# Two-layer decoder: line and linear attention, cross attention, routed expert layers

A Trainium2 kernel in raw Bass, and a series of changes to it. Each change is traced through the code, then its result is given.

`decoder` runs two layers over 16 batches of 112 tokens, with the running activations held in the SBUF tensor `g.x`. Each phase (line or linear attention, cross queries, cross attention, routing, experts, combine) opens one block with a stream for each engine that it uses, and counted semaphores order the producers and consumers of each buffer. `steps` peels the first `lead` and last `tail` steps and loops over the rest, and engines work on different batches at once; in `line_attention` the scores of a batch come two steps after its projections. `cross_attention` scores the next batch while it finishes the current one, and `route` picks two experts per token in layer 0 and one in layer 1. Every phase ends in `close`, which clears its semaphores and places an all-engine barrier.

## The inputs

The reference program's inputs, by name, type and shape:

~~~text
x: float32 [16, 112, 256]
ctx_512: float32 [16, 375, 128]
L0_attn_W1_q: float32 [64, 256]
L0_attn_W2_q: float32 [64, 256]
L0_attn_W1_k: float32 [64, 256]
L0_attn_W2_k: float32 [64, 256]
L0_attn_W_v: float32 [256, 256]
L0_attn_b_v: float32 [256]
L0_attn_W_out: float32 [256, 256]
L0_attn_b_out: float32 [256]
L0_xattn_Wq: float32 [256, 256]
L0_xattn_bq: float32 [256]
L0_xattn_Wk: float32 [128, 256]
L0_xattn_bk: float32 [256]
L0_xattn_Wv: float32 [128, 256]
L0_xattn_bv: float32 [256]
L0_xattn_Wo: float32 [256, 256]
L0_xattn_bo: float32 [256]
L0_ffn_Wr: float32 [256, 8]
L0_ffn_br: float32 [8]
L0_ffn_W1: float32 [8, 256, 1024]
L0_ffn_b1: float32 [8, 1024]
L0_ffn_W2: float32 [8, 1024, 256]
L0_ffn_b2: float32 [8, 256]
L1_attn_Wq: float32 [256, 256]
L1_attn_Wk: float32 [256, 256]
L1_attn_Wv: float32 [256, 256]
L1_attn_Wg: float32 [256, 256]
L1_attn_Wo: float32 [256, 256]
L1_attn_lepe_w: float32 [256, 1, 5]
L1_attn_lepe_b: float32 [256]
L1_xattn_Wq: float32 [256, 256]
L1_xattn_Wkv: float32 [512, 128]
L1_xattn_Wo: float32 [256, 256]
L1_ffn_router_W: float32 [256, 8]
L1_ffn_router_b: float32 [8]
L1_ffn_W1: float32 [8, 256, 1024]
L1_ffn_b1: float32 [8, 1024]
L1_ffn_W2: float32 [8, 1024, 256]
L1_ffn_b2: float32 [8, 256]
~~~

## The kernel

This version passes the check below. Parts that the changes do not touch are left out, as marked.

~~~python
from contextlib import ExitStack
from types import SimpleNamespace
import numpy as np
import concourse.bass as bass
from concourse import mybir
F32 = mybir.dt.float32
BF16 = mybir.dt.bfloat16
I32 = mybir.dt.int32
ALU = mybir.AluOpType
ACT = mybir.ActivationFunctionType
AX = mybir.AxisListType.X
NB, S, D = 16, 112, 256
NT = NB * S
CL, CD, CT = 375, 128, 125
NC3 = CL // CT
H, HD = 16, 16
P = 128
NE, FF = 8, 1024
FJ = FF // P
LN_EPS = 1e-5
PLUCKER_SCALE = 6.0 ** -0.5
CROSS_SCALE = HD ** -0.5
MH, MD = 8, 32
TAPS = 5
SLOTS = 128
W_ROW = 2 * FF + FJ + FJ * D
Q_PARTS = (0, 0, 1, 1, 0, 2)
K_PARTS = (0, 1, 0, 1, 2, 0)
KROWS = 16 * len(Q_PARTS)
KMAX = KROWS + 3
def expert_tiles(top):
    return (top * NT + NE * (SLOTS - 1)) // SLOTS
class Phase:
    def __init__(self, nc, name):
        self.nc, self.name, self.ctx, self.sems = nc, name, ExitStack(), []
    def sb(self, name, shape, dt=F32):
        return self.ctx.enter_context(self.nc.sbuf_tensor(f"{self.name}_{name}", shape, dt))
    def ps(self, name, shape, dt=F32):
        return self.ctx.enter_context(self.nc.psum_tensor(f"{self.name}_ps_{name}", shape, dt))
    def sem(self, *names):
        made = [self.nc.alloc_semaphore(f"{self.name}_{n}") for n in names]
        self.sems += made
        return made if len(made) > 1 else made[0]
    def close(self):
        self.nc.clear_and_free_semaphores(self.sems)
        self.nc.all_engine_barrier()
        self.ctx.close()
def reused(eng, sem, n):
    if not isinstance(n, int) or n > 0:
        eng.wait_ge(sem, n)
def live(t, lag):
    return not isinstance(t, int) or 0 <= t - lag < NB
def upto(n):
    return min(n, NB) if isinstance(n, int) else n
def steps(eng, total, lead, tail, unroll, body):
    for t in range(lead):
        body(t, t % unroll)
    with eng.Fori(lead // unroll, (total - tail) // unroll) as i:
        for u in range(unroll):
            body(unroll * i + u, u)
    for t in range(total - tail, total):
        body(t, t % unroll)
def persistent(nc, ctx):
    def sb(name, shape, dt=F32):
        return ctx.enter_context(nc.sbuf_tensor(name, shape, dt))
    g = SimpleNamespace()
    g.x = sb("x", [S, NB, D])
    g.mv = sb("mv", [S, NB, 2])
    g.rstd = sb("rstd", [S, NB])
    g.x_new = sb("x_new", [S, D])
    g.x_stats = sb("x_stats", [S, 6])
    g.x_mv = sb("x_mv", [S, 2])
    g.nhalf = sb("nhalf", [S, 2 * NB])
    g.ident = sb("ident", [P, P])
    g.identb = sb("identb", [P, P], BF16)
    g.ones = sb("ones", [P, P])
    g.w_l0 = sb("w_l0", [P, 2, 512])
    g.wo_l0 = sb("wo_l0", [P, 2, D])
# ... lines 79 to 96 left out
def row_scales(pool, g, s_rstd):
    pool.tensor_scalar(g.rstd[:, :], g.mv[:, :, 1], LN_EPS, None, ALU.add).then_inc(s_rstd, 1)
    pool.wait_ge(s_rstd, 1)
    pool.tensor_tensor(g.rstd[:, :], g.rstd[:, :], g.nhalf[:, 0:NB], ALU.pow).then_inc(s_rstd, 1)
# ... lines 101 to 103 left out
def add_to_x(dve, g, ps, b, s_x):
    xb = g.x[:, bass.ds(b, 1), :]
    new, stats, mv = g.x_new[:, :], g.x_stats[:, :], g.x_mv[:, :]
    dve.tensor_tensor(new, xb, ps, ALU.add).then_inc(s_x, 1)
    dve.wait_ge(s_x, 5 * b + 1)
    dve.bn_stats(stats, new).then_inc(s_x, 1)
    dve.wait_ge(s_x, 5 * b + 2)
    dve.tensor_scalar(xb, new, 1.0, None, ALU.mult).then_inc(s_x, 1)
    dve.bn_aggr(mv, stats).then_inc(s_x, 1)
    dve.wait_ge(s_x, 5 * b + 4)
# ... lines 114 to 141 left out
        def _(pool):
            pool.memset(g.ident[:, :], 0.0).then_inc(s_pool, 1)
            pool.memset(g.ones[:, :], 1.0).then_inc(s_pool, 1)
            pool.memset(g.nhalf[:, :], -0.5)
            pool.wait_ge(s_pool, 1)
            pool.affine_select(g.ident[:, :], g.ident[:, :], [[-1, P]], ALU.not_equal, 1.0, base=0,
                               channel_multiplier=1).then_inc(s_pool, 1)
        @block.vector
        def _(dve):
            dve.wait_ge(s_x, 16)
            for b in range(NB):
                dve.bn_stats(st[:, b, :], g.x[:, b, :]).then_inc(s_dve, 1)
            for b in range(NB):
                dve.wait_ge(s_dve, b + 1)
                dve.bn_aggr(g.mv[:, b, :], st[:, b, :])
            dve.wait_ge(s_w, 16 * 19)
            dve.tensor_scalar(g.wq_x[:, :, :, :].rearrange("p l c n -> p (l c n)"),
                              g.wq_x[:, :, :, :].rearrange("p l c n -> p (l c n)"), CROSS_SCALE, None, ALU.mult)
            dve.tensor_scalar(g.bq_x[:, :], g.bq_x[:, :], CROSS_SCALE, None, ALU.mult)
            dve.wait_ge(s_pool, 3)
            dve.tensor_copy(g.identb[:, :], g.ident[:, :])
    ph.close()
def context_prep(nc, g, A, k_dram, v_dram):
# ... lines 165 to 179 left out
    NOUT = 3
    with nc.Block() as block:
        @block.gpsimd
        def _(pool):
            def body(b, u):
                reused(pool, transposed, b - 1)
                pool.dma_start(cin[:, u], A["ctx"][bass.ds(b, 1)].rearrange("o (c p) d -> p (o c) d", p=CT)) \
                    .then_inc(ctx_in[u], 16)
            steps(pool, NB, 2, 0, 2, body)
        @block.sync
        def _(sp):
            def body(b, u):
                for l in range(2):
                    sp.wait_ge(part2, 2 * b + l + 1)
                    sp.dma_start(k_dram[l, bass.ds(b, 1)].rearrange("o i (m p) t -> p (o i m) t", p=P),
                                 kp[:, u, l].rearrange("p i m t -> p (i m) t")).then_inc(stored[u], 16)
                sp.wait_ge(v_copied, 3 * b + 3)
                sp.dma_start(v_dram[:, bass.ds(b, 1)].rearrange("l o p n -> p (l o) n"),
                             vo[:, u].rearrange("p l c h e -> p l (c h e)")).then_inc(stored[u], 16)
            steps(sp, NB, 0, 0, 2, body)
            for u in range(2):
                sp.wait_ge(stored[u], 16 * NOUT * (NB // 2))
# ... lines 202 to 237 left out
        def _(act):
            act.wait_ge(ones_set, 1)
            def body(b, u, stores=None):
                act.wait_ge(transposed, b + 1)
                act.activation(cT[:, u, :], pT[u][:, 0:CL], ACT.Copy).then_inc(ctx_t, 1)
                if stores is not None:
                    act.wait_ge(stored[u], stores)
                for l in range(2):
                    for m in range(2):
# ... lines 247 to 250 left out
                        else:
                            act.activation(kp[:, u, l, 0, m, :], pK[2 + m][:, 0:CL], ACT.Copy).then_inc(part0, 1)
                for c in range(NC3):
                    act.wait_ge(v_made, 3 * b + c + 1)
# ... lines 255 to 268 left out
        def _(dve):
            dve.memset(vo[:, :, :, :, :, HD:HD + 1].rearrange("p u l c h e -> p (u l c h) e"), 1.0).then_inc(ones_set, 1)
            def body(b, u):
                for l in range(2):
                    reused(dve, part2, 2 * b - 1 + l)
                    for m in range(2):
                        dve.wait_ge(part0, 4 * b + 2 * l + m + 1)
                        bias = g.bk_x[:, m:m + 1] if l == 0 else 0.0
                        dve.scalar_tensor_tensor(r[:, l, m, :], pK[2 * l + m][:, 0:CL], bias, kp[:, u, l, 0, m, :],
                                                 ALU.add, ALU.subtract).then_inc(left, 1)
                for l in range(2):
                    dve.wait_ge(part1, 2 * b + l + 1)
                    dve.tensor_tensor(kp[:, u, l, 2], r[:, l], kp[:, u, l, 1], ALU.subtract).then_inc(part2, 1)
            steps(dve, NB, 2, 0, 2, body)
    ph.close()
def line_attention(nc, g):
# ... lines 285 to 301 left out
    mask = ph.sb("mask", [S, 4, S])
    rs = ph.sb("rs", [S, H])
    ao = ph.sb("ao", [S, D])
    aoT = ph.sb("aoT", [P, 2, S])
    warm = ph.sb("warm", [S, 1])
    b0, b1, b2, b3 = [ph.ps(f"b{i}", [P, 512]) for i in range(4)]
    bs = [ph.ps(f"s{j}", [P, 512]) for j in range(4)]
    O = b0[0:S, 0:H * (HD + 1)].rearrange("q (h e) -> q h e", h=H)
    rstd, x_normed, x_turned, x_t, projected = ph.sem("rstd", "xnormed", "xturned", "x_t", "projected")
    points, v_copied, products, chain = ph.sem("points", "v_copied", "products", "chain")
    inv_done, q_ready, k_ready = ph.sem("inv", "q_ready", "k_ready")
    q_turned, k_turned, q_t, k_t = ph.sem("q_turned", "k_turned", "q_t", "k_t")
    scored, exped, squared, masked, valued = ph.sem("scored", "exped", "squared", "masked", "valued")
    sums, normed, o_turned, o_t, out_made, x_added = ph.sem("sums", "normed", "o_turned", "o_t", "out_made", "x_added")
    set_v, set_p, mask_set = ph.sem("set_v", "set_p", "mask_set")
    T = NB + 3
    with nc.Block() as block:
        @block.tensor
        def _(pe):
            def body(t, u):
                if live(t, 3):
                    b = t - 3
                    pe.wait_ge(normed, b + 1)
                    pe.wait_ge(q_t, upto(b + 2))
                    for c in range(2):
# ... lines 327 to 349 left out
                if live(t, 2):
# ... lines 351 to 354 left out
                    for j in range(4):
                        for c in range(4):
                            last = pe.matmul(bs[j][0:S, c * S:(c + 1) * S], lkT[32 * j:32 * j + 32, c, :],
                                             lqT[32 * j:32 * j + 32, c, :], start=True, stop=True)
                        last.then_inc(scored, 1)
                if live(t, 1):
                    b = t - 1
# ... lines 362 to 373 left out
                if live(t, 2):
                    b = t - 2
                    reused(pe, x_t, t + 1 if live(t, 0) else 0)
                    for j in range(4):
                        pe.wait_ge(masked, 4 * b + j + 1)
                        for c in range(4):
                            h = 4 * c + j
                            last = pe.matmul(b0[0:S, h * (HD + 1):(h + 1) * (HD + 1)], e[j][:, c, :],
                                             v[:, bass.ds(b, 1), h, :], start=True, stop=True)
                    last.then_inc(valued, 1)
            pe.wait_ge(set_v, 2)
            pe.wait_ge(set_p, 2)
            steps(pe, T, 3, 4, 1, body)
        @block.scalar
        def _(act):
            def body(t, u):
# ... lines 390 to 394 left out
                    act.activation(xT[:, :, :].rearrange("p c t -> p (c t)"), b0[:, 0:2 * S], ACT.Copy).then_inc(x_t, 1)
                    act.wait_ge(projected, t + 1)
                    reused(act, products, 4 * t)
                    made = b1[0:S, 0:D].rearrange("t (r n i) -> t r n i", r=2, i=4)
                    act.activation(pts[:, :, :, 0:4], made, ACT.Copy)
                    act.activation(pts[:, :, :, 4:6], made[:, :, :, 1:3], ACT.Copy).then_inc(points, 1)
                    act.activation(v[:, bass.ds(t, 1), :, 0:HD], b1[0:S, D:2 * D].rearrange("t (o h e) -> t o h e", o=1, h=H),
                                   ACT.Copy).then_inc(v_copied, 1)
                if live(t, 2):
                    b = t - 2
                    for j in range(4):
                        act.wait_ge(scored, 4 * b + j + 1)
                        reused(act, valued, b)
                        act.activation(e[j][:, :, :].rearrange("k c q -> k (c q)"), bs[j][0:S, 0:4 * S], ACT.Exp,
                                       scale=PLUCKER_SCALE / 2).then_inc(exped, 1)
                    for j in range(4):
                        act.wait_ge(exped, 4 * b + j + 1)
                        act.activation(e[j][:, :, :], e[j][:, :, :], ACT.Square).then_inc(squared, 1)
                if live(t, 1):
                    act.wait_ge(q_turned, t - 1 + 1)
                    act.activation(lqT[:, :, :].rearrange("p c t -> p (c t)"), b2[:, 0:4 * S], ACT.Copy).then_inc(q_t, 1)
            act.activation(warm[:, :], g.mv[:, 0, 0:1], ACT.Exp)
            steps(act, T, 3, 4, 1, body)
        @block.vector
        def _(dve):
            dve.memset(v[:, :, :, HD:HD + 1].rearrange("t b h e -> t (b h) e"), 1.0).then_inc(set_v, 1)
            dve.memset(lq[:, :, :], 0.0).then_inc(set_v, 1)
            def body(t, u):
                if live(t, 3):
                    b = t - 3
                    dve.wait_ge(valued, b + 1)
                    dve.reciprocal(rs[:, :], O[:, :, HD]).then_inc(sums, 1)
                    dve.wait_ge(sums, b + 1)
                    dve.tensor_tensor(ao[:, :].rearrange("q (h e) -> q h e", h=H), O[:, :, 0:HD],
                                      rs[:, :].unsqueeze(2).to_broadcast([S, H, HD]), ALU.mult).then_inc(normed, 1)
                    dve.wait_ge(out_made, b + 1)
                    add_to_x(dve, g, b3[0:S, 0:D], b, x_added)
                if live(t, 2):
                    b = t - 2
                    for j in range(4):
                        dve.wait_ge(squared, 4 * b + j + 1)
                        dve.tensor_tensor(e[j][:, :, :], e[j][:, :, :], mask[:, :, :], ALU.mult).then_inc(masked, 1)
                if live(t, 1):
                    dve.wait_ge(k_turned, t - 1 + 1)
                    dve.tensor_copy(lkT[:, :, :].rearrange("p c t -> p (c t)"), b3[:, 0:4 * S]).then_inc(k_t, 1)
                if live(t, 0):
                    dve.wait_ge(points, t + 1)
                    p1, p2 = pts[:, 0], pts[:, 1]
                    first = [S, C2, 3]
                    dve.tensor_tensor(m1[:, :, 0:3], p1[:, :, 0:1].to_broadcast(first), p2[:, :, 1:4], ALU.mult).then_inc(products, 1)
                    dve.tensor_tensor(m1[:, :, 3:6], p1[:, :, 2:5], p2[:, :, 3:6], ALU.mult).then_inc(products, 1)
                    dve.tensor_tensor(m2[:, :, 0:3], p2[:, :, 0:1].to_broadcast(first), p1[:, :, 1:4], ALU.mult).then_inc(products, 1)
                    dve.tensor_tensor(m2[:, :, 3:6], p1[:, :, 3:6], p2[:, :, 2:5], ALU.mult).then_inc(products, 1)
# ... lines 448 to 451 left out
                    dve.wait_ge(chain, 4 * t + 2)
                    dve.tensor_reduce(ss[:, :], sq[:, :, :], AX, ALU.add).then_inc(chain, 1)
                    dve.wait_ge(chain, 4 * t + 3)
                    dve.tensor_scalar(ss[:, :], ss[:, :], 1e-24, None, ALU.max).then_inc(chain, 1)
                if not isinstance(t, int) or t + 1 < NB:
                    reused(dve, x_turned, t + 1)
# ... lines 458 to 472 left out
        def _(pool):
            row_scales(pool, g, rstd)
            pool.memset(lk[:, :, :], 0.0).then_inc(set_p, 1)
            pool.memset(mask[:, :, :], 1.0).then_inc(mask_set, 1)
            pool.wait_ge(mask_set, 1)
            pool.affine_select(mask[:, :, :], mask[:, :, :], [[0, 4], [1, S]], ALU.is_ge, 0.0, base=0,
                               channel_multiplier=-1).then_inc(set_p, 1)
            def body(t, u):
                pool.wait_ge(chain, 4 * t + 4)
                pool.tensor_tensor(inv[:, :], ss[:, :], g.nhalf[:, :], ALU.pow).then_inc(inv_done, 1)
            steps(pool, NB, 1, 1, 1, body)
    ph.close()
def cross_queries(nc, g, layer, q_dram, qpack, kpack):
    ph = Phase(nc, f"xq{layer}")
    G, GT = NB // 4, 4 * S
# ... lines 488 to 495 left out
    with nc.Block() as block:
# ... lines 497 to 534 left out
        def _(dve):
            dve.wait_ge(rstd, 2)
            def body(i, u):
                for n in range(4):
                    reused(dve, x_turned, 4 * i + n - 1)
                    layer_norm(dve, g, xn[:, n % 2:n % 2 + 1, :], 4 * i + n).then_inc(x_normed, 1)
                for m in range(2):
                    dve.wait_ge(part0, 2 * i + m + 1)
                    bias = g.bq_x[:, m:m + 1] if layer == 0 else 0.0
                    dve.scalar_tensor_tensor(r[:, m, :], bq[m][:, 0:GT], bias, qp[:, 0, m, :],
                                             ALU.add, ALU.subtract).then_inc(left, 1)
                dve.wait_ge(part1, i + 1)
                dve.tensor_tensor(qp[:, 2], r[:, :, :], qp[:, 1], ALU.subtract).then_inc(part2, 1)
            steps(dve, G, 1, 0, 1, body)
        @block.gpsimd
        def _(pool):
            row_scales(pool, g, rstd)
            pool.wait_ge(rstd, 2)
            pool.memset(kpack[KROWS:KMAX, :, :, :], 1.0).then_inc(ones_set, 1)
        @block.sync
        def _(sp):
            def body(i, u):
                sp.wait_ge(part2, i + 1)
                for n in range(3):
                    sp.dma_start(q_dram[n, :, bass.ds(i * GT, GT)].rearrange("(m p) t -> p m t", p=P), qp[:, n]) \
                        .then_inc(stored, 16)
                sp.wait_ge(stored, 48 * (i + 1))
                for n, part in enumerate(Q_PARTS):
                    sp.dma_start(qpack[16 * n:16 * n + 16, :, bass.ds(i * GT, GT)],
                                 q_dram[part, :, bass.ds(i * GT, GT)].rearrange("(h d) t -> d h t", d=HD)).then_inc(packed, 16)
            for i in range(G):
                body(i, 0)
            sp.wait_ge(packed, 16 * len(Q_PARTS) * G)
    ph.close()
def cross_attention(nc, g, layer, k_dram, v_dram, qpack, kpack):
    ph = Phase(nc, f"xa{layer}")
    PAIRS = H // 2
    VW = NC3 * H * (HD + 1)
# ... lines 573 to 581 left out
    aoT = ph.sb("aoT", [P, 2, S])
    warm = ph.sb("warm", [S, 1])
    bsc = [ph.ps(f"s{u}", [P, 512]) for u in range(2)]
    bp = [ph.ps(f"p{u}", [P, 2, 512]) for u in range(2)]
    bo = ph.ps("o", [P, 512])
    bm = ph.ps("m", [P, 512])
    O = bo[0:S, 0:H * (HD + 1)].rearrange("q (h e) -> q h e", h=H)
    k_in = ph.sem("k0", "k1", "k2")
    scored, maxed, chain, nm_turned, nm_t, nm_in = ph.sem("scored", "maxed", "chain", "nm_turned", "nm_t", "nm_in")
    shifted, exped, valued, sums, normed = ph.sem("shifted", "exped", "valued", "sums", "normed")
    o_turned, o_t, out_made, x_added, padded = ph.sem("o_turned", "o_t", "out_made", "x_added", "padded")
    LOADS = 16 * (len(K_PARTS) + 1)
    with nc.Block() as block:
        @block.sync
        def _(sp):
            def load(b, slot):
                for n, part in enumerate(K_PARTS):
                    sp.dma_start(kpack[16 * n:16 * n + 16, slot:slot + 1, :, :],
                                 k_dram[layer, bass.ds(b, 1), part].rearrange("o (h d) t -> d o h t", d=HD)).then_inc(k_in[slot], 16)
                sp.dma_start(vb[:, slot].rearrange("p c h e -> p (c h e)"),
                             v_dram[layer, bass.ds(b, 1)].rearrange("o p n -> (o p) n")).then_inc(k_in[slot], 16)
            def shift_rows(b):
                sp.wait_ge(nm_t, b + 1)
                for j in range(3):
                    sp.dma_start(qpack[KROWS + j:KROWS + j + 1, :, bass.ds(b * S, S)], nmT[H * j:H * j + H, :]) \
                        .then_inc(nm_in, 16)
            for b in range(3):
                load(b, b)
            shift_rows(0)
            def body(b, u):
                if not isinstance(b, int) or b + 1 < NB:
                    shift_rows(b + 1)
                if not isinstance(b, int) or b + 3 < NB:
                    sp.wait_ge(valued, PAIRS * (b + 1))
                    load(b + 3, u)
            steps(sp, NB, 0, 4, 3, body)
        @block.tensor
        def _(pe):
            def score(b, slot, h):
                reused(pe, maxed, H * b + h - 1)
                pe.matmul(bsc[h % 2][0:S, 0:CL], qpack[0:KROWS, h, bass.ds(b * S, S)], kpack[0:KROWS, slot, h, :],
                          start=True, stop=True).then_inc(scored, 1)
            def wait_k(b, slot, loads):
                pe.wait_ge(k_in[slot], LOADS * loads)
            def shift_turn(b):
                pe.wait_ge(chain, 5 * b + 5)
                reused(pe, x_added, 5 * (b - 1))
                pe.transpose(bm[:, :].bitcast(BF16)[:, 0:S], nmp[:, :, :].rearrange("t j h -> t (j h)"),
                             g.identb[0:S, 0:S]).then_inc(nm_turned, 1)
            def shifted_scores(b, slot, q):
                reused(pe, exped, PAIRS * b + q - 1)
                for i in range(2):
# ... lines 634 to 637 left out
                last.then_inc(shifted, 1)
            def values(b, slot, q):
                pe.wait_ge(exped, PAIRS * b + q + 1)
                if q == 0:
                    reused(pe, normed, b)
                for i in range(2):
                    h = 2 * q + i
                    for c in range(NC3):
                        last = pe.matmul(bo[0:S, h * (HD + 1):(h + 1) * (HD + 1)], p[q % 2][:, i, c * S:(c + 1) * S],
                                         vb[:, slot, c, h, :], start=(c == 0), stop=(c == NC3 - 1))
                last.then_inc(valued, 1)
            def out_turn(b):
                pe.wait_ge(normed, b + 1)
# ... lines 651 to 657 left out
                    last = pe.matmul(bm[0:S, 0:D], aoT[:, c, :], g.wo_x[:, layer, c, :], start=(c == 0),
                                     stop=(c == 1 and layer == 1))
                if layer == 0:
                    last = pe.matmul(bm[0:S, 0:D], g.ones[0:1, 0:S], g.rows[0:1, 3, :], start=False, stop=True)
                last.then_inc(out_made, 1)
            def body(b, slot, loads):
                first = isinstance(b, int) and b == 0
                more = not isinstance(b, int) or b + 1 < NB
                pe.wait_ge(nm_in, 48 * (b + 1))
                if more:
                    wait_k(b + 1, (slot + 1) % 3, loads)
                for q in range(PAIRS):
                    if more and q < 4:
                        for h in range(4 * q, 4 * q + 4):
                            score(b + 1, (slot + 1) % 3, h)
                    shifted_scores(b, slot, q)
                    if q > 0:
                        values(b, slot, q - 1)
                    if q == 1 and not first:
                        out_turn(b - 1)
                    if q == 3 and not first:
                        out_product(b - 1)
                    if q == 5 and more:
                        shift_turn(b + 1)
                values(b, slot, PAIRS - 1)
            pe.wait_ge(padded, 1)
            wait_k(0, 0, 1)
            for h in range(H):
                score(0, 0, h)
# ... lines 687 to 696 left out
        def _(act):
# ... lines 698 to 703 left out
            def exps(b, q):
                act.wait_ge(shifted, PAIRS * b + q + 1)
                reused(act, valued, PAIRS * b + q - 1)
                act.activation(p[q % 2][:, :, :], bp[q % 2][0:CT, :, 0:NC3 * S], ACT.Exp).then_inc(exped, 1)
            def body(b, u):
                for q in range(PAIRS):
                    exps(b, q)
                    if q == 1 and not (isinstance(b, int) and b == 0):
                        out_copy(b - 1)
                    if q == 5 and (not isinstance(b, int) or b + 1 < NB):
                        shift_copy(b + 1)
# ... lines 715 to 719 left out
        def _(dve):
            def maxima(b, h0, h1):
                for h in range(h0, h1):
                    dve.wait_ge(scored, H * b + h + 1)
                    dve.tensor_reduce(mx[:, h:h + 1], bsc[h % 2][0:S, 0:CL], AX, ALU.max).then_inc(maxed, 1)
            def shift_parts(b):
                dve.wait_ge(maxed, H * b + H)
                dve.tensor_scalar(nm[:, :], mx[:, :], -1.0, None, ALU.mult).then_inc(chain, 1)
                dve.wait_ge(chain, 5 * b + 1)
                dve.tensor_copy(nmp[:, 0, :], nm[:, :]).then_inc(chain, 1)
# ... lines 730 to 735 left out
            def normalise(b):
                dve.wait_ge(valued, PAIRS * (b + 1))
                dve.reciprocal(rs[:, :], O[:, :, HD]).then_inc(sums, 1)
                dve.wait_ge(sums, b + 1)
                dve.tensor_tensor(ao[:, :].rearrange("q (h e) -> q h e", h=H), O[:, :, 0:HD],
# ... lines 741 to 744 left out
            def body(b, u):
                first = isinstance(b, int) and b == 0
                more = not isinstance(b, int) or b + 1 < NB
                if not first:
                    normalise(b - 1)
                if more:
                    maxima(b + 1, 0, H)
                if not first:
                    finish(b - 1)
                if more:
                    shift_parts(b + 1)
# ... lines 756 to 762 left out
def linear_attention(nc, g):
    ph = Phase(nc, "lin")
    PAD = TAPS // 2
# ... lines 766 to 790 left out
    T = NB + 3
    def rows(ap):
        return ap.rearrange("p c t -> p (c t)")
    with nc.Block() as block:
# ... lines 795 to 885 left out
        def _(dve):
# ... lines 887 to 894 left out
            def body(t, u):
# ... lines 896 to 919 left out
                if live(t, 2):
# ... lines 921 to 934 left out
                    dve.wait_ge(g_copied, b + 1)
                    dve.tensor_tensor(rows(o1[:, :, :]), rows(o1[:, :, :]), rows(conv[:, :, :]), ALU.add).then_inc(added, 1)
                    dve.wait_ge(added, b + 1)
                    reused(dve, out_made, b)
# ... lines 939 to 942 left out
        def _(pool):
# ... lines 944 to 952 left out
            def body(t, u):
                if live(t, 0):
                    pool.wait_ge(roped, 3 * t + 3)
                    reused(pool, q_turned, t)
                    pool.tensor_tensor(qk[:, :], t1[:, :], t2[:, :], ALU.add).then_inc(qk_done, 1)
                if live(t, 2):
                    b = t - 2
                    pool.wait_ge(inverted, b + 1)
                    reused(pool, gated, b)
                    pool.tensor_tensor(rows(o1[:, :, :]), rows(num[:, :, :]), rows(den[:, :, :]), ALU.mult) \
                        .then_inc(divided, 1)
            steps(pool, T, 3, 4, 1, body)
    ph.close()
def route(nc, g, layer, top, xn_dram, wrow, xrow_tile):
    ph = Phase(nc, f"rt{layer}")
    NTILE = expert_tiles(top)
    MT = NT // SLOTS
    BE = NB * NE
# ... lines 971 to 1009 left out
    with nc.Block() as block:
        @block.tensor
        def _(pe):
            def body(b, u):
                pe.wait_ge(x_normed, b + 1)
                reused(pe, x_t, b)
                for c in range(2):
                    last = pe.transpose(bt[:, c * S:(c + 1) * S], xn[:, bass.ds(b, 1), c * P:(c + 1) * P], g.ident[0:S, 0:S])
                last.then_inc(x_turned, 1)
                pe.wait_ge(x_t, b + 1)
                col = bl[0:S, bass.ds(b * NE, NE)]
                for c in range(2):
                    pe.matmul(col, xT[:, c, :], g.wr[:, layer, c, :], start=(c == 0), stop=False)
                pe.matmul(col, g.ones[0:1, 0:S], g.br[0:1, layer, :], start=False, stop=True).then_inc(logits, 1)
# ... lines 1024 to 1037 left out
                    i = k * NB + b
                    last = pe.matmul(bt[:, 0:2 * NTILE], at_place[:, i, :], token[:, i, :, :].rearrange("t r m -> t (r m)"),
                                     start=(i == 0), stop=(i == top * NB - 1))
            last.then_inc(located, 1)
        @block.scalar
        def _(act):
            for b in range(NB):
                act.wait_ge(x_turned, b + 1)
                reused(act, logits, b)
                act.activation(xT[:, :, :].rearrange("p c t -> p (c t)"), bt[:, 0:2 * S], ACT.Copy).then_inc(x_t, 1)
            if top == 2:
                act.wait_ge(expd, 1)
                act.activation(ex[:, :], dl[:, :], ACT.Tanh, scale=0.5).then_inc(expd, 1)
            else:
                act.wait_ge(expd, 1)
                act.activation(exps[:, :, :], tmp[:, :, :], ACT.Exp).then_inc(expd, 1)
            act.wait_ge(w_turned, 1)
            for n in range(4):
                act.activation(g.wtT[:, n * 4 * S:(n + 1) * 4 * S], bw[n][0:NE, 0:4 * S], ACT.Copy)
        @block.vector
        def _(dve):
            dve.wait_ge(rstd, 2)
            for b in range(NB):
                layer_norm(dve, g, xn[:, b:b + 1, :], b).then_inc(x_normed, 1)
            done = [0]
            def link(ins):
                done[0] += 1
                ins.then_inc(chain, 1)
                dve.wait_ge(chain, done[0])
            def over_e(ap):
                return ap.unsqueeze(2).to_broadcast([S, NB, NE])
# ... lines 1069 to 1074 left out
            link(dve.tensor_reduce(i1[:, :], cand[:, :, :], AX, ALU.min))
            link(dve.tensor_tensor(oh1[:, :, :], em8[:, :, :], over_e(i1[:, :]), ALU.is_equal))
            if top == 2:
                link(dve.scalar_tensor_tensor(lg2[:, :, :], oh1[:, :, :], -3e38, lg[:, :, :], ALU.mult, ALU.add))
                link(dve.tensor_reduce(m2[:, :], lg2[:, :, :], AX, ALU.max))
                link(dve.tensor_tensor(eq[:, :, :], lg2[:, :, :], over_e(m2[:, :]), ALU.is_equal))
                link(dve.tensor_tensor(cand[:, :, :], eq[:, :, :], em8[:, :, :], ALU.mult))
                link(dve.tensor_reduce(i2[:, :], cand[:, :, :], AX, ALU.min))
                link(dve.tensor_tensor(oh2[:, :, :], em8[:, :, :], over_e(i2[:, :]), ALU.is_equal))
                dve.tensor_tensor(one_hot_sum[:, :, :], oh1[:, :, :], oh2[:, :, :], ALU.add).then_inc(chosen, 1)
                dve.tensor_tensor(dl[:, :], m2[:, :], m1[:, :], ALU.subtract).then_inc(expd, 1)
                dve.wait_ge(expd, 2)
                dve.tensor_scalar(g.wtop[:, 0, :], ex[:, :], -0.5, 0.5, ALU.mult, ALU.add)
                link(dve.tensor_scalar(g.wtop[:, 1, :], ex[:, :], 0.5, 0.5, ALU.mult, ALU.add))
                link(dve.tensor_tensor(wt[:, :, :], oh1[:, :, :], over_e(g.wtop[:, 0, :]), ALU.mult))
                link(dve.tensor_tensor(tmp[:, :, :], oh2[:, :, :], over_e(g.wtop[:, 1, :]), ALU.mult))
                dve.tensor_tensor(wt[:, :, :], wt[:, :, :], tmp[:, :, :], ALU.add).then_inc(weighed, 1)
            else:
                dve.tensor_copy(one_hot_sum[:, :, :], oh1[:, :, :]).then_inc(chosen, 1)
                dve.tensor_tensor(tmp[:, :, :], lg[:, :, :], over_e(m1[:, :]), ALU.subtract).then_inc(expd, 1)
                dve.wait_ge(expd, 2)
                link(dve.tensor_reduce(sm[:, :], exps[:, :, :], AX, ALU.add))
                link(dve.reciprocal(g.wtop[:, 0, :], sm[:, :]))
                dve.tensor_tensor(wt[:, :, :], oh1[:, :, :], over_e(g.wtop[:, 0, :]), ALU.mult).then_inc(weighed, 1)
            dve.wait_ge(counted, 1)
            link(dve.memset(cum[:, 0, :], 0.0))
# ... lines 1101 to 1159 left out
        def _(sp):
            for b in range(0, NB, 4):
                sp.wait_ge(x_normed, b + 4)
                sp.dma_start(xn_dram.rearrange("(b t) d -> t b d", t=S)[:, b:b + 4, :], xn[:, b:b + 4, :]).then_inc(stored, 16)
            sp.wait_ge(stored, 16 * (NB // 4))
    ph.close()
def experts(nc, g, layer, top, w_dram, xn_dram, y_dram, wrow, xrow_tile):
    ph = Phase(nc, f"ex{layer}")
    NTILE = expert_tiles(top)
    NW = 4
# ... lines 1170 to 1184 left out
    TAIL = NTILE % NW
    def bias(slot, j):
        return w[:, slot, 2 * FF + j:2 * FF + j + 1]
    with nc.Block() as block:
        @block.gpsimd
        def _(pool):
            def pick(m, slot):
                pool.tensor_copy(now[:, slot, 0:1], xrow_tile[:, bass.ds(m, 1)])
                pool.tensor_copy(now[:, slot, 1:2], wrow[:, bass.ds(m, 1)]).then_inc(picked, 1)
            def gather(m, slot):
                pool.wait_ge(picked, m + 1)
                pick(m + 1, (slot + 1) % NW)
                pool.indirect_dma_start(xg[:, slot, :], None, xn_dram, bass.IndirectOffsetOnAxis(ap=now[:, slot, 0:1], axis=0)) \
                    .then_inc(x_in[slot], 16)
                pool.indirect_dma_start(w[:, slot, :], None, w_dram, bass.IndirectOffsetOnAxis(ap=now[:, slot, 1:2], axis=0)) \
                    .then_inc(w_in[slot], 16)
            pick(0, 0)
            for m in range(2):
                gather(m, m)
            def body(m, u):
                if not isinstance(m, int) or m + 2 < NTILE:
                    reused(pool, y_made, m)
                    gather(m + 2, (u + 2) % NW)
            steps(pool, NTILE, 0, TAIL if TAIL >= 2 else TAIL + NW, NW, body)
# ... lines 1209 to 1247 left out
        def _(act):
            def body(m, u):
                act.wait_ge(x_turned, m + 1)
                reused(act, h_made, 4 * m)
                act.activation(xT[:, :, :].rearrange("p c t -> p (c t)"), bt[:, 0:2 * SLOTS], ACT.Copy).then_inc(x_t, 1)
                for k in (0, 2):
                    act.wait_ge(h_made, 4 * m + k + 1)
                    for i in range(2):
                        last = act.activation(hT[:, u % 2, 2 * k + i, :], bh[k][:, i * SLOTS:(i + 1) * SLOTS], ACT.Relu,
                                              bias=bias(u, 2 * k + i))
                    last.then_inc(h_act, 1)
            steps(act, NTILE, 0, TAIL, NW, body)
        @block.vector
        def _(dve):
            def body(m, u):
                for k in (1, 3):
                    dve.wait_ge(h_made, 4 * m + k + 1)
                    for i in range(2):
                        last = dve.tensor_scalar(hT[:, u % 2, 2 * k + i, :], bh[k][:, i * SLOTS:(i + 1) * SLOTS],
                                                 bias(u, 2 * k + i), 0.0, ALU.add, ALU.max)
                    last.then_inc(h_dve, 1)
# ... lines 1269 to 1287 left out
        def _(sp):
            def body(m, u):
                sp.wait_ge(y_copied, m + 1)
                sp.dma_start(y_dram[bass.ds(m * SLOTS, SLOTS), :], y[:, u % 2, :]).then_inc(stored[u % 2], 16)
            steps(sp, NTILE, 0, TAIL, NW, body)
            for u in range(2):
                sp.wait_ge(stored[u], 16 * ((NTILE - u + 1) // 2))
    ph.close()
def combine(nc, g, layer, top, y_dram, out):
    ph = Phase(nc, f"cb{layer}")
    yg = ph.sb("yg", [S, 4, top, D])
# ... lines 1299 to 1303 left out
    with nc.Block() as block:
        @block.gpsimd
        def _(pool):
            def pick(b, u):
                pool.tensor_copy(now[:, u, :], g.yrow[:, 0:top, bass.ds(b, 1)].rearrange("t k o -> t (k o)")).then_inc(picked, 1)
            def body(b, u):
                pool.wait_ge(picked, b + 1)
                reused(pool, x_added, 5 * (b - 2))
                if not isinstance(b, int) or b + 1 < NB:
                    pick(b + 1, (u + 1) % 4)
                for k in range(top):
                    pool.indirect_dma_start(yg[:, u, k, :], None, y_dram,
                                            bass.IndirectOffsetOnAxis(ap=now[:, u, k:k + 1], axis=0)).then_inc(y_in[u], 16)
            pick(0, 0)
            steps(pool, NB, 4, 4, 4, body)
        @block.tensor
        def _(pe):
            for b in range(NB):
                reused(pe, weighed, b - 1)
                pe.matmul(bb[b % 2][0:S, 0:D], g.wtT[:, b * S:(b + 1) * S], g.b2[:, layer, :], start=True, stop=True).then_inc(biased, 1)
        @block.vector
        def _(dve):
            def body(b, u, loads):
                dve.wait_ge(biased, b + 1)
                dve.wait_ge(y_in[u], 16 * top * loads)
                reused(dve, x_added, 5 * (b - 1) + 1)
                dve.scalar_tensor_tensor(sum0[:, :], yg[:, u, 0, :], g.wtop[:, 0, bass.ds(b, 1)], bb[u % 2][0:S, 0:D],
                                         ALU.mult, ALU.add).then_inc(weighed, 1)
                dve.wait_ge(weighed, b + 1)
                if top == 2:
                    dve.scalar_tensor_tensor(sum0[:, :], yg[:, u, 1, :], g.wtop[:, 1, bass.ds(b, 1)], sum0[:, :],
                                             ALU.mult, ALU.add).then_inc(second, 1)
                    dve.wait_ge(second, b + 1)
                add_to_x(dve, g, sum0[:, :], b, x_added)
            for u in range(4):
                body(u, u, 1)
            with dve.Fori(1, NB // 4) as i:
                for u in range(4):
                    body(4 * i + u, u, i + 1)
        @block.sync
        def _(sp):
            if out is not None:
                with sp.Fori(0, NB) as b:
                    sp.wait_ge(x_added, 5 * b + 3)
                    sp.dma_start(out[bass.ds(b, 1)].rearrange("o t d -> t o d"), g.x[:, bass.ds(b, 1), :]).then_inc(stored, 16)
                sp.wait_ge(stored, 16 * NB)
    ph.close()
def decoder(nc, A, out):
    k_dram = nc.dram_tensor("k_parts", (2, NB, 3, D, CL), BF16, kind="Internal").ap()
    v_dram = nc.dram_tensor("v_ones", (2, NB, CT, NC3 * H * (HD + 1)), F32, kind="Internal").ap()
    q_dram = nc.dram_tensor("q_parts", (2, 3, D, NT), BF16, kind="Internal").ap()
    xn_dram = [nc.dram_tensor(f"xn{l}", (NT, D), F32, kind="Internal").ap() for l in range(2)]
    y_dram = [nc.dram_tensor(f"ys{l}", (expert_tiles(2 - l) * SLOTS, D), F32, kind="Internal").ap() for l in range(2)]
    with ExitStack() as ctx:
        g = persistent(nc, ctx)
        load_constants(nc, g, A)
        context_prep(nc, g, A, k_dram, v_dram)
        for layer in range(2):
            top = 2 - layer
            (line_attention, linear_attention)[layer](nc, g)
            with nc.sbuf_tensor(f"qpack{layer}", [KMAX, H, NT], BF16) as qpack, \
                    nc.sbuf_tensor(f"kpack{layer}", [KMAX, 3, H, CL], BF16) as kpack:
                cross_queries(nc, g, layer, q_dram[layer], qpack, kpack)
                cross_attention(nc, g, layer, k_dram, v_dram, qpack, kpack)
            n = expert_tiles(top)
            with nc.sbuf_tensor(f"wrow{layer}", [P, n + 1], I32) as wrow, \
                    nc.sbuf_tensor(f"xrow{layer}", [P, n + 1], I32) as xrow:
                route(nc, g, layer, top, xn_dram[layer], wrow, xrow)
                experts(nc, g, layer, top, A[f"experts{layer}"], xn_dram[layer], y_dram[layer], wrow, xrow)
            combine(nc, g, layer, top, y_dram[layer], out if layer == 1 else None)
def rope_tables():
    inv = np.float32(1.0) / np.float32(10000.0) ** (np.arange(0, MD, 2, dtype=np.float32) / np.float32(MD))
    freqs = np.arange(S, dtype=np.float32)[:, None] * inv.astype(np.float32)[None, :]
    emb = np.concatenate([freqs, freqs], axis=-1).astype(np.float64)
    sign = np.concatenate([-np.ones(MD // 2), np.ones(MD // 2)])
    return np.stack([np.tile(np.cos(emb), (1, MH)), np.tile(np.sin(emb) * sign, (1, MH))]).astype(np.float32)
def layout(i):
    a = {k: np.asarray(v) for k, v in i.items()}
    out = {"x": a["x"], "ctx": a["ctx_512"]}
    out["w_l0"] = np.concatenate([a[f"L0_attn_{n}"].T for n in ("W1_q", "W1_k", "W2_q", "W2_k", "W_v")], axis=1)
    out["wo_l0"] = a["L0_attn_W_out"].T
    out["wq_x"] = np.stack([a["L0_xattn_Wq"], a["L1_xattn_Wq"].T])
# ... lines 1386 to 1404 left out
def kernel(**inputs):
# ... lines 1406 to 1409 left out
    for name, a in layout(inputs).items():
        arrays[f"in_{name}"] = a
        args[name] = nc.dram_tensor(f"in_{name}", a.shape, mybir.dt.from_np(a.dtype), kind="ExternalInput").ap()
    out = nc.dram_tensor("out_x", (NB, S, D), F32, kind="ExternalOutput").ap()
# ... lines 1414 to 1417 left out
~~~

## The check

Each version is built for the chip and then run in the instruction-level simulator with its race detector on. The run must end, and the outputs must be finite and agree with the reference within bounds. A version can fail by a data race (a PSUM bank conflict among them), a semaphore race, a deadlock, NaN or inf, wrong values, a read of memory that it has not written, or a refusal by the build. The simulator fills memory that was never written with NaN and refuses most reads of bytes that still belong to an earlier tile.

## Change 1, to the kernel above

This one passes the check and is taken as given; a later change starts from it.

~~~diff
--- before.py
+++ after.py
@@ -1348,7 +1348,7 @@
                     sp.dma_start(out[bass.ds(b, 1)].rearrange("o t d -> t o d"), g.x[:, bass.ds(b, 1), :]).then_inc(stored, 16)
                 sp.wait_ge(stored, 16 * NB)
     ph.close()
-def decoder(nc, A, out):
+def decoder(nc, A, out, stop=99):
     k_dram = nc.dram_tensor("k_parts", (2, NB, 3, D, CL), BF16, kind="Internal").ap()
     v_dram = nc.dram_tensor("v_ones", (2, NB, CT, NC3 * H * (HD + 1)), F32, kind="Internal").ap()
     q_dram = nc.dram_tensor("q_parts", (2, 3, D, NT), BF16, kind="Internal").ap()
~~~

## Change 2, on top of change 1

This one passes the check and is taken as given; a later change starts from it.

~~~diff
--- before.py
+++ after.py
@@ -1,5 +1,4 @@
 from contextlib import ExitStack
-from types import SimpleNamespace
 import numpy as np
 import concourse.bass as bass
 from concourse import mybir
@@ -60,10 +59,12 @@
             body(unroll * i + u, u)
     for t in range(total - tail, total):
         body(t, t % unroll)
+class Kept:
+    pass
 def persistent(nc, ctx):
     def sb(name, shape, dt=F32):
         return ctx.enter_context(nc.sbuf_tensor(name, shape, dt))
-    g = SimpleNamespace()
+    g = Kept()
     g.x = sb("x", [S, NB, D])
     g.mv = sb("mv", [S, NB, 2])
     g.rstd = sb("rstd", [S, NB])
@@ -591,6 +592,7 @@
     shifted, exped, valued, sums, normed = ph.sem("shifted", "exped", "valued", "sums", "normed")
     o_turned, o_t, out_made, x_added, padded = ph.sem("o_turned", "o_t", "out_made", "x_added", "padded")
     LOADS = 16 * (len(K_PARTS) + 1)
+    SCORE_AT = [((0, 1), (2,)), ((3, 4), (5, 6)), ((7, 8), (9, 10)), ((11, 12), (13,)), ((14, 15), ())]
     with nc.Block() as block:
         @block.sync
         def _(sp):
@@ -1360,17 +1362,27 @@
         context_prep(nc, g, A, k_dram, v_dram)
         for layer in range(2):
             top = 2 - layer
-            (line_attention, linear_attention)[layer](nc, g)
-            with nc.sbuf_tensor(f"qpack{layer}", [KMAX, H, NT], BF16) as qpack, \
-                    nc.sbuf_tensor(f"kpack{layer}", [KMAX, 3, H, CL], BF16) as kpack:
-                cross_queries(nc, g, layer, q_dram[layer], qpack, kpack)
-                cross_attention(nc, g, layer, k_dram, v_dram, qpack, kpack)
-            n = expert_tiles(top)
-            with nc.sbuf_tensor(f"wrow{layer}", [P, n + 1], I32) as wrow, \
-                    nc.sbuf_tensor(f"xrow{layer}", [P, n + 1], I32) as xrow:
-                route(nc, g, layer, top, xn_dram[layer], wrow, xrow)
-                experts(nc, g, layer, top, A[f"experts{layer}"], xn_dram[layer], y_dram[layer], wrow, xrow)
-            combine(nc, g, layer, top, y_dram[layer], out if layer == 1 else None)
+            if stop > 3 * layer:
+                (line_attention, linear_attention)[layer](nc, g)
+            if stop > 3 * layer + 1:
+                with nc.sbuf_tensor(f"qpack{layer}", [KMAX, H, NT], BF16) as qpack, \
+                        nc.sbuf_tensor(f"kpack{layer}", [KMAX, 3, H, CL], BF16) as kpack:
+                    cross_queries(nc, g, layer, q_dram[layer], qpack, kpack)
+                    cross_attention(nc, g, layer, k_dram, v_dram, qpack, kpack)
+            if stop > 3 * layer + 2:
+                n = expert_tiles(top)
+                with nc.sbuf_tensor(f"wrow{layer}", [P, n + 1], I32) as wrow, \
+                        nc.sbuf_tensor(f"xrow{layer}", [P, n + 1], I32) as xrow:
+                    route(nc, g, layer, top, xn_dram[layer], wrow, xrow)
+                    experts(nc, g, layer, top, A[f"experts{layer}"], xn_dram[layer], y_dram[layer], wrow, xrow)
+                combine(nc, g, layer, top, y_dram[layer], out if layer == 1 else None)
+        if stop < 6:
+            done = nc.alloc_semaphore("dbg")
+            with nc.Block() as block:
+                @block.sync
+                def _(sp):
+                    sp.dma_start(out.rearrange("b t d -> t b d"), g.x[:, :, :]).then_inc(done, 16)
+                    sp.wait_ge(done, 16)
 def rope_tables():
     inv = np.float32(1.0) / np.float32(10000.0) ** (np.arange(0, MD, 2, dtype=np.float32) / np.float32(MD))
     freqs = np.arange(S, dtype=np.float32)[:, None] * inv.astype(np.float32)[None, :]
~~~

## Change 3, to the kernel above

~~~diff
--- before.py
+++ after.py
@@ -1084,8 +1084,9 @@
                 dve.tensor_tensor(one_hot_sum[:, :, :], oh1[:, :, :], oh2[:, :, :], ALU.add).then_inc(chosen, 1)
                 dve.tensor_tensor(dl[:, :], m2[:, :], m1[:, :], ALU.subtract).then_inc(expd, 1)
                 dve.wait_ge(expd, 2)
-                dve.tensor_scalar(g.wtop[:, 0, :], ex[:, :], -0.5, 0.5, ALU.mult, ALU.add)
-                link(dve.tensor_scalar(g.wtop[:, 1, :], ex[:, :], 0.5, 0.5, ALU.mult, ALU.add))
+                link(dve.tensor_scalar(sm[:, :], ex[:, :], 1.0, None, ALU.add))
+                link(dve.reciprocal(g.wtop[:, 0, :], sm[:, :]))
+                link(dve.tensor_tensor(g.wtop[:, 1, :], ex[:, :], g.wtop[:, 0, :], ALU.mult))
                 link(dve.tensor_tensor(wt[:, :, :], oh1[:, :, :], over_e(g.wtop[:, 0, :]), ALU.mult))
                 link(dve.tensor_tensor(tmp[:, :, :], oh2[:, :, :], over_e(g.wtop[:, 1, :]), ALU.mult))
                 dve.tensor_tensor(wt[:, :, :], wt[:, :, :], tmp[:, :, :], ALU.add).then_inc(weighed, 1)
~~~

The change computes `g.wtop` for the top-two case of `route` as the reciprocal of `ex` plus one and that reciprocal times `ex`, through `sm`. Two things are to be checked: whether `sm` is allocated, free and ordered by `link` at each of its uses when `top` is 2, and whether the function that the scalar engine stores in `ex` is the one these formulas require.

`sm` is not new to `route`: the `else:` branch fills it with `dve.tensor_reduce(sm[:, :], exps[:, :, :], AX, ALU.add)`, one value per token and batch, the shape of `dl`. Only one branch is built for a given `top`. Each new line stands in `link`, which raises `chain` and waits for `done[0]`, so the reciprocal reads a finished `sm` and the product a finished `g.wtop[:, 0, :]`. This place holds.

With d for `dl`, the softmax weights are 1/(1+e^d) and e^d/(1+e^d). The new lines compute 1/(1+`ex`) and `ex`/(1+`ex`), so `ex` must be e^d. The scalar engine's line is still `act.activation(ex[:, :], dl[:, :], ACT.Tanh, scale=0.5)`.

At d = -1, `ex` is -0.462 and `sm` 0.538, so the weights are 1.859 and -0.859 where 0.731 and 0.269 belong. At d = 0 they are 1 and 0. `combine` scales the expert rows of layer 0 by these, and `g.x` carries the wrong sums to the output.

Verdict: it gives wrong values.

Result: the version gave wrong values.

~~~text
output 0 (16, 112, 256): relative error 1.077e+00 (under 2e-2 is asked for); farthest at (12, 19, 245): -103.31475830078125 for -43362.24609375
~~~

## Change 4, on top of change 2

~~~diff
--- before.py
+++ after.py
@@ -669,10 +669,13 @@
                 if more:
                     wait_k(b + 1, (slot + 1) % 3, loads)
                 for q in range(PAIRS):
-                    if more and q < 4:
-                        for h in range(4 * q, 4 * q + 4):
+                    if more and q < 5:
+                        for h in SCORE_AT[q][0]:
                             score(b + 1, (slot + 1) % 3, h)
                     shifted_scores(b, slot, q)
+                    if more and q < 5:
+                        for h in SCORE_AT[q][1]:
+                            score(b + 1, (slot + 1) % 3, h)
                     if q > 0:
                         values(b, slot, q - 1)
                     if q == 1 and not first:
~~~

The change spreads the `score` calls for the next batch over five steps of `q`, before and after `shifted_scores`, as `SCORE_AT` lists them. Two things are to be checked: whether `SCORE_AT` issues each head once, in the order that the counts of `scored` and `maxed` assume, and whether the tensor engine's waits in the new order can all be met by the vector and scalar engines.

`SCORE_AT` lists heads 0, 1 and 2; 3 to 6; 7 to 10; 11 to 13; 14 and 15: sixteen heads, each once, ascending, in five entries for `q` from 0 to 4. So head `h` of batch `b + 1` still raises `scored` to `H * (b + 1) + h + 1`, the count `maxima` awaits. The `maxed` wait in `score` still means that head `h - 2`, the last holder of `bsc[h % 2]`, has been reduced.

On the vector engine only `normalise(b - 1)` stands before `maxima(b + 1, 0, H)`. It waits for `valued` at 8b, which the tensor engine raised at the end of its previous batch, so each head is reduced once scored. `finish(b - 1)` and `shift_parts(b + 1)` now wait for head 15, issued at `q` = 4. The tensor engine asks for their counts, `chain` at 5(b+1)+5 and `x_added` at 5b, in `shift_turn(b + 1)` at `q == 5`, after that head.

On the scalar engine `exps` waits for `shifted` and `valued`, whose producers keep their mutual order. `wait_k` precedes the loop, and the scores write only the `bsc` banks. Every wait can be met.

Verdict: it passes the check.

Result: the version passed the check.

## Change 5, to the kernel above

~~~diff
--- before.py
+++ after.py
@@ -1047,7 +1047,7 @@
                 act.activation(xT[:, :, :].rearrange("p c t -> p (c t)"), bt[:, 0:2 * S], ACT.Copy).then_inc(x_t, 1)
             if top == 2:
                 act.wait_ge(expd, 1)
-                act.activation(ex[:, :], dl[:, :], ACT.Tanh, scale=0.5).then_inc(expd, 1)
+                act.activation(ex[:, :], dl[:, :], ACT.Exp).then_inc(expd, 1)
             else:
                 act.wait_ge(expd, 1)
                 act.activation(exps[:, :, :], tmp[:, :, :], ACT.Exp).then_inc(expd, 1)
~~~

The change makes the scalar engine store the `Exp` of `dl` in `ex` for the top-two case of `route`, in place of the `Tanh` of half of `dl`. Two things are to be checked: whether `dl` stays in a range where the values in `ex` are finite, and whether the vector engine's formulas for `g.wtop` turn the value in `ex` into the two softmax weights.

`lg2` is the logits with the first choice lowered by 3e38, and `m2` is its maximum. `dl` is `m2` minus `m1`, the second logit less the first, so it is at most 0 and its `Exp` lies between 0 and 1. The vector engine raises `expd` to 1 after `dl`; the scalar engine waits for 1 and raises it to 2; the vector engine waits for 2 before it reads `ex`. Range and order hold.

The vector engine's formulas are `-0.5, 0.5, ALU.mult, ALU.add` into `g.wtop[:, 0, :]` and `0.5, 0.5, ALU.mult, ALU.add` into `g.wtop[:, 1, :]`. With d for `dl`, 0.5 - 0.5·tanh(d/2) equals 1/(1+e^d), the softmax weight of the first choice. They therefore need the tanh in `ex`.

With e^d they give 0.5 - 0.5·e^d and 0.5 + 0.5·e^d. At d = -1 these are 0.316 and 0.684, where 0.731 and 0.269 belong; at d = 0 they are 0 and 1 for two equal weights. For every d up to 0 the second choice outweighs the first. `combine` applies them to the expert rows of layer 0, so the sums added to `g.x` are wrong.

Verdict: it gives wrong values.

Result: the version gave wrong values.

~~~text
output 0 (16, 112, 256): relative error 1.050e+00 (under 2e-2 is asked for); farthest at (12, 19, 245): 78.06534576416016 for -43362.24609375
~~~
